# A change to a kernel

A Trainium2 kernel in raw Bass. Each change is traced through the code before it is run; then its result is given, and at the end why.

## The inputs

From the reference program:

~~~python
kernel_name = 'mk_macaron_d1_jaxref_r4_230e6f'
~~~

The reference program's inputs, by name, type and shape:

~~~text
L0_attn_X: float32 [1, 4096, 256]
L0_attn_Wq: float32 [256, 256]
L0_attn_Wk: float32 [256, 256]
L0_attn_Wv: float32 [256, 256]
L0_attn_Wo: float32 [256, 256]
L0_attn_We: float32 [32, 256]
L0_ffn_w_gate: float32 [704, 256]
L0_ffn_w_up: float32 [704, 256]
L0_ffn_w_down: float32 [256, 704]
~~~

## The kernel

This version passes the check below. Parts that the changes do not touch are left out, as marked.

~~~python
from contextlib import ExitStack, contextmanager
import numpy as np
import concourse.bass as bass
from concourse import mybir
F32 = mybir.dt.float32
F32R = mybir.dt.float32r
I32 = mybir.dt.int32
ALU = mybir.AluOpType
ACT = mybir.ActivationFunctionType
AX = mybir.AxisListType
P = 128
T = 4096
TT = T // P
D = 256
KD = D // P
H = 16
# ... lines 17 to 23 left out
QB = 512
NQB = T // QB
# ... lines 26 to 28 left out
HEADS = 2
STEPS = H // HEADS * NQB
# ... lines 31 to 56 left out
def has_next(b):
    return not isinstance(b, int) or b + 1 < NQB
# ... lines 59 to 71 left out
def weights_phase(nc, sem, weights, ident, x_all, x_in, stats, out_w):
    wg, wu, wd, wq, wk, wv, wo, we = weights
    with ExitStack() as ctx:
# ... lines 75 to 78 left out
        raw = [sb(f"raw{m}", [P, width]) for m, width in enumerate(WIDTH)]
        xn = [sb(f"w_xn{m}", [P, width]) for m, width in enumerate(WIDTH)]
        step_sb = [sb(f"w_step{m}", [P, width]) for m, width in enumerate(WIDTH)]
        scale_sb = [sb(f"w_scale{m}", [P, nb]) for m, nb in enumerate(NB)]
# ... lines 83 to 88 left out
        inv = [small_ps[:, n * 96:n * 96 + nb] for n, nb in enumerate(NB)]
# ... lines 90 to 95 left out
        X_LOADS = 4
# ... lines 97 to 102 left out
        for m, name in enumerate(["q", "k", "v", "o"]):
            turns = [(raw_attn[m][:, r, k * P:(k + 1) * P], P, k * D + r * P) for k in range(KD) for r in range(KD)]
            units.append((3 + m, turns, KD * D, out_w[name + "_hi"].rearrange("p a b -> p (a b)"), out_w[name + "_lo"].rearrange("p a b -> p (a b)")))
        turns = [(raw_e[:, k * P:(k + 1) * P], DE, k * DE) for k in range(KD)]
        units.append((7, turns, KD * DE, out_w["e_hi"][:, :, 0:DE], out_w["e_lo"][:, :, 0:DE]))
        def gate_up_units(m, tiles, col):
            for k in range(KD):
                turns = [(raw[m][:, t * D + k * P:t * D + (k + 1) * P], P, t * P) for t in range(tiles)]
                cols = slice(col, col + tiles * P)
                units.append((m, turns, tiles * P, out_w["gu_hi"][:, k, cols], out_w["gu_lo"][:, k, cols]))
        def down_units():
            for k in range(0, KI, 4):
                n = min(4, KI - k)
                turns = [(raw[2][:, r * IP + (k + j) * P:r * IP + (k + j + 1) * P], P, j * D + r * P) for j in range(n) for r in range(KD)]
                units.append((2, turns, n * D, out_w["d_hi"][:, k:k + n, :].rearrange("p a b -> p (a b)"), out_w["d_lo"][:, k:k + n, :].rearrange("p a b -> p (a b)")))
# ... lines 118 to 123 left out
        with nc.Block() as block:
            @block.sync
            def _(sp):
# ... lines 127 to 134 left out
                for c in range(X_LOADS):
                    tiles = slice(c * TT // X_LOADS, (c + 1) * TT // X_LOADS)
                    sp.dma_start(x_all[:, tiles, :], xv[:, tiles, :]).then_inc(x_loaded[c], 16)
            @block.gpsimd
            def _(pool):
                pool.memset(ident[:, :], 0.0).then_inc(ident_ready, 1)
                pool.wait_ge(ident_ready, 1)
                pool.affine_select(out=ident[:, :], in_=ident[:, :], compare_op=ALU.not_equal, fill=1.0,
                                   base=0, pattern=[[-1, P]], channel_multiplier=1).then_inc(ident_ready, 1)
# ... lines 144 to 162 left out
            def _(dve):
# ... lines 164 to 209 left out
            def _(pe):
                pe.wait_ge(ident_ready, 2)
                for u, (m, turns, *_) in enumerate(units):
                    if m < 2:
                        pe.wait_ge(w_back, m + 1)
                    elif m == 2:
# ... lines 216 to 224 left out
            def _(act):
                for m, w in enumerate([wq, wk, wv, wo]):
# ... lines 227 to 273 left out
def ffn_phase(nc, sem, tag, x_all, norm, ident, reload, w, out, saves, x_spill):
    stats, mean, var, tmp, rstd, root = norm
    with ExitStack() as ctx:
# ... lines 277 to 324 left out
        with nc.Block() as block:
            @block.sync
            def _(sp):
                if out is not None:
# ... lines 329 to 342 left out
            def _(pool):
# ... lines 344 to 366 left out
            def _(dve):
# ... lines 368 to 391 left out
                def statistics(t):
                    if out is None:
# ... lines 394 to 476 left out
                if out is None:
                    dve.wait_ge(stats_ready, TT)
            @block.scalar
            def _(act):
# ... lines 481 to 543 left out
            def _(pe):
# ... lines 545 to 561 left out
                def turn_h(t, n):
# ... lines 563 to 568 left out
                    elif not is_first(t):
# ... lines 570 to 582 left out
                if reload is not None:
# ... lines 584 to 620 left out
class Queries:
    COARSE = (3, 2)
    def __init__(self, sem, slots, late_slots, scratch):
        self.scratch = scratch
        take = iter([slots[:, n * QB:(n + 1) * QB] for n in range(slots.shape[1] // QB)] + late_slots)
        self.coarse = [[next(take) for _ in range(count)] for count in self.COARSE]
        self.cross = [next(take) for _ in range(2)]
# ... lines 628 to 631 left out
        self.coarse_loaded = [[sem(f"coarse_queries{head}_{n}") for n in range(count)] for head, count in enumerate(self.COARSE)]
        self.cross_loaded = [sem(f"cross_queries{n}") for n in range(2)]
        self.low_loaded = [[sem(f"low_queries{head}_{n}") for n in range(2)] for head in range(HEADS)]
# ... lines 635 to 651 left out
def head_of(s, head):
    return s // NQB * HEADS + head
def tokens(s):
    return slice(s % NQB * QB, (s % NQB + 1) * QB)
# ... lines 656 to 676 left out
def projection_phase(nc, sem, x_all, norm, ident, w, area, v_all, scratch, x_spilled, first, slots):
    stats, mean, var, tmp, rstd, root = norm
    with ExitStack() as ctx:
# ... lines 680 to 698 left out
        for b in range(NQB):
            OUT.append(OUT[-1] + len(PROD) + (len(V_BANKS) if b < NQB - KEPT else 0))
        def store(eng, b, slot, part):
            n, cols = b % 2, slice(b * QB, (b + 1) * QB)
            rows = (s_hi if part == "hi" else s_lo)[n][:, slot, :].bitcast(F32)
            if slot < 4:
                place = int((part == "lo") == (slot >= 2))
                dst = scratch["qk"[slot // 2]][slot % 2 * P:(slot % 2 + 1) * P, place, cols]
            else:
                place = int(part == "lo")
                dst, rows = scratch["c_key" if slot == 4 else "c_query"][place * DE:(place + 1) * DE, cols], rows[0:DE, :]
            eng.dma_start(dst, rows).then_inc(saved[n], 16)
        with nc.Block() as block:
            @block.gpsimd
            def _(pool):
                pool.memset(slots[:, :].bitcast(F32), 0.0).then_inc(slots_filled, 1)
                pool.memset(v_all[:, :, :, DK:DK + 1], 1.0).then_inc(slots_filled, 1)
            @block.sync
            def _(sp):
                def body(b, n):
                    for slot in range(NS):
                        sp.wait_ge(hi_ready, NS * b + slot + 1)
                        sp.wait_ge(lo_ready, NS * b + slot + 1)
                        if b < NQB - 1:
                            store(sp, b, slot, "hi")
                        store(sp, b, slot, "lo")
                def wait_for_block(b):
                    sp.wait_ge(saved[b % 2], 16 * SAVES * (b // 2 + 1))
                for b in range(NQB):
# ... lines 728 to 735 left out
                    elif b in (3, 5):
# ... lines 737 to 741 left out
                for n in range(2):
                    sp.wait_ge(saved[n], 16 * SAVES * NQB // 2)
                sp.wait_ge(x_spilled, 16 * TT)
            @block.vector
            def _(dve):
# ... lines 747 to 760 left out
                def body(b, n):
# ... lines 762 to 765 left out
                    for i, (bank, scale, slot) in enumerate(SPLITS):
# ... lines 767 to 769 left out
                        dve.scalar_tensor_tensor(out=s_lo[n][:, slot, :], in0=out_ps[:, bank, :], scalar=scale, in1=s_hi[n][:, slot, :].bitcast(F32),
# ... lines 771 to 773 left out
                for b in range(NQB):
                    body(b, b % 2)
            @block.scalar
            def _(act):
# ... lines 778 to 784 left out
                def body(b, n):
                    if b >= 2:
                        act.wait_ge(saved[n], 8 * SAVES * (b - n))
                    for i, (bank, scale, slot) in enumerate(SPLITS):
# ... lines 789 to 791 left out
                        if slot == 5:
                            act.wait_ge(lo_ready, NS * b + 5)
                        act.activation(s_hi[n][:, slot, :], out_ps[:, bank, :], ACT.Copy, scale=scale).then_inc(hi_ready, 1)
                        if b == NQB - 1:
                            act.wait_ge(hi_ready, NS * b + i + 1)
                            store(act, b, slot, "hi")
                    if b >= NQB - KEPT:
                        return
                    for v, bank in enumerate(V_BANKS):
                        act.wait_ge(out_ready, OUT[b] + len(PROD) + 1 + v)
                        for i in range(2):
                            last = act.activation(v_all[:, :, b * QT + 2 * v + i, 0:DK],
                                                  out_ps[:, bank, i * D:(i + 1) * D].rearrange("p (h i) -> p h i", h=H), ACT.Copy)
                        last.then_inc(v_copied, 1)
                x_hi(0, 0)
                for b in range(NQB):
                    body(b, b % 2)
            @block.tensor
            def _(pe):
                def turn(b):
                    pe.wait_ge(xh_ready, b + 1)
                    if not is_first(b):
                        pe.wait_ge(xlo_ready, b)
                    for k in range(KD):
                        for j in range(QT):
                            last = pe.transpose(xt_ps[:, k, j * P:(j + 1) * P], xh[:, j, k * P:(k + 1) * P], ident[:, :])
                    last.then_inc(xt_ready, 1)
                def body(b, n):
                    pe.wait_ge(xlo_ready, b + 1)
                    for name, col, bank in PROD:
                        if bank == NEXT_AFTER and has_next(b):
                            turn(b + 1)
                        if not is_first(b):
                            pe.wait_ge(lo_ready, NS * (b - 1) + SPLIT_BY[bank])
                            if bank == V_BANKS[1] and b <= NQB - KEPT:
                                pe.wait_ge(v_copied, 2 * b)
                        cols = slice(col, col + P)
                        for k in range(KD):
                            last = three_products(pe, out_ps[:, bank, :], w[name + "_hi"][:, k, cols], w[name + "_lo"][:, k, cols],
                                                  xt_hi[n][:, k, :], xt_lo[n][:, k, :], k == 0, k == KD - 1)
                        last.then_inc(out_ready, 1)
                    if b >= NQB - KEPT:
                        return
                    for v, bank in enumerate(V_BANKS):
                        if v == 1:
                            pe.wait_ge(lo_ready, NS * b + SPLIT_BY[bank])
                        for i in range(2):
                            tok = slice((2 * v + i) * P, (2 * v + i + 1) * P)
                            for k in range(KD):
                                last = three_products(pe, out_ps[:, bank, i * D:(i + 1) * D], xt_hi[n][:, k, tok], xt_lo[n][:, k, tok],
                                                      w["v_hi"][:, k, :], w["v_lo"][:, k, :], k == 0, k == KD - 1)
                        last.then_inc(out_ready, 1)
                keep_running(pe, out_ps[:, V_BANKS[0], :], area[:, 0:P], area[:, 0:512], 15)
                turn(0)
                keep_running(pe, out_ps[:, V_BANKS[0], :], area[:, 0:P], area[:, 0:512], 8)
                for b in range(NQB):
                    body(b, b % KEPT)
                keep_running(pe, out_ps[:, V_BANKS[0], :], area[:, 0:P], area[:, 0:512], 32)
COARSE = 3
RING = 8
PAIRS = KT // 2
# ... lines 853 to 863 stand in the diff
            for r in range(2):
                if pattern[r][k] == "C":
                    wave.append((r, None, "coarse", products[r], count))
# ... lines 867 to 877 stand in the diff
GROUP_SEGMENTS, TILES_ENDED = group_of_waves()
# ... lines 879 to 884 stand in the diff
LOW_ROWS = M_ROW + 1 + DK
KEY_PIECES = 5
class Sums:
    ROWS = DK + 1
    BOTH = 32 + DK + 1
    def __init__(self, nc, ctx, sem, inverses, at):
        sb = lambda name, shape: ctx.enter_context(nc.sbuf_tensor(name, shape, F32))
        self.at = at
        self.ot, self.half = sb("ot", [2 * 32 + self.BOTH, QB]), sb("half", [self.BOTH, QB])
        self.total = sb("total", [self.BOTH, QB])
        self.few, self.wide = sb("few", [HEADS * DK, QB // DK]), sb("wide", [32 + DK, QB])
        self.inverses = inverses
        self.ot_ready, self.moved, self.total_ready = sem("ot_ready"), sem("ot_moved"), sem("total_ready")
        self.few_loaded, self.inv_ready, self.inv_saved = sem("few_loaded"), sem("inv_ready"), sem("inv_saved")
        self.spread, self.result_ready, self.stored, self.late_stored = sem("spread"), sem("result_ready"), sem("stored"), sem("late_stored")
    def copy_sum(self, sp, s):
        sp.wait_ge(self.total_ready, s + 1)
        for head in range(HEADS):
            row = 32 * head + DK
            sp.dma_start(self.few[channels(head), :], self.total[row:row + 1, :]).then_inc(self.few_loaded, 16)
    def save_inverse(self, sp, s):
        sp.wait_ge(self.inv_ready, s + 1)
        sp.dma_start(self.inverses[bass.ds(s, 1), :].rearrange("s (p c) -> (s p) c", p=HEADS * DK), self.few[:, :]).then_inc(self.inv_saved, 16)
    def spread_inverse(self, sp, s):
        sp.wait_ge(self.inv_saved, 16 * (s + 1))
        for head in range(HEADS):
            sp.dma_start(self.wide[32 * head:32 * head + DK, :],
                         self.inverses[bass.ds(s, 1), head * QB:(head + 1) * QB].to_broadcast([DK, QB])).then_inc(self.spread, 16)
    def store(self, sp, s, stored):
        for head in range(HEADS):
            first = head_of(s, head) * DK % P
            sp.dma_start(self.at[first:first + DK, head_of(s, head) * DK // P, tokens(s)], self.wide[32 * head:32 * head + DK, :]).then_inc(stored, 16)
    def add_halves(self, eng, s):
        eng.wait_ge(self.ot_ready, s + 2)
        eng.tensor_copy(self.half[:, :], self.ot[2 * 32:2 * 32 + self.BOTH, :]).then_inc(self.moved, 1)
        eng.wait_ge(self.moved, s + 1)
        eng.tensor_tensor(self.total[:, :], self.ot[0:self.BOTH, :], self.half[:, :], ALU.add).then_inc(self.total_ready, 1)
    def invert(self, eng, s):
        eng.wait_ge(self.few_loaded, 16 * HEADS * (s + 1))
        eng.reciprocal(self.few[:, :], self.few[:, :]).then_inc(self.inv_ready, 1)
    def multiply(self, eng, s):
        eng.wait_ge(self.spread, 16 * HEADS * (s + 1))
        eng.tensor_tensor(self.wide[:, :], self.total[0:32 + DK, :], self.wide[:, :], ALU.mult).then_inc(self.result_ready, 1)
def attention_phase(nc, sem, ident, v_all, scratch, sums, first_keys, probs, reload, first, area, second_low, parts, w):
    with ExitStack() as ctx:
        sb = lambda name, shape, dt=F32: ctx.enter_context(nc.sbuf_tensor(name, shape, dt))
        key_a = [first_keys[0], sb("key_a1", [P, T // 2], F32R)]
        key_low = [[first_keys[1], sb("key_b1", [P, T // 2], F32R)], [second_low, sb("key_d1", [P, T // 2], F32R)]]
        key_c = area[:, 2 * QB:2 * QB + T // 2]
        queries = first.queries
        tops = [sb(f"tops{n}", [P, HEADS * QT, KB]) for n in range(2)]
        neg_max = [sb(f"neg_max{n}", [P, HEADS * QT], F32R) for n in range(2)]
        fine = [ctx.enter_context(nc.psum_tensor(f"fine{n}", [P, 2, QB], F32)) for n in range(2)]
        coarse = [ctx.enter_context(nc.psum_tensor(f"coarse{n}", [P, 512], F32)) for n in range(COARSE)]
        o_ps = ctx.enter_context(nc.psum_tensor("o_ps", [P, QB], F32))
        first_banks = [fine[0][:, 0, :]] + [bank[:, :] for bank in coarse]
        idle_banks = [fine[0][:, 1, :], fine[1][:, 0, :], fine[1][:, 1, :], o_ps[:, :]]
        v_banks = [fine[1][:, n, :] for n in range(2)]
# ... lines 943 to 951 left out
        m_loaded = [[sem(f"m_loaded{head}_{n}") for n in range(2)] for head in range(HEADS)]
        late_v, late_copied, part_ready = sem("late_v"), sem("late_copied"), sem("part_ready")
        table_loaded, negated = sem("table_loaded"), sem("negated")
        fine_ready, probs_ready, pv_done = sem("fine_ready"), sem("probs_ready"), sem("pv_done")
        coarse_ready, tops_ready, neg_ready = sem("coarse_ready"), sem("tops_ready"), sem("neg_ready")
        TILES = 2 * HEADS * PAIRS
        P_LEAD, V_LEAD = 2 * TILES_IN_GROUP, 4
        C_DMAS, K_DMAS, LOW_KEYS_DMAS, M_DMAS = [16 * 4, 16 * 2], 16 * 2, 16 * 8, 16 * 2 * QT
        LATE = KEPT * QT // 2
        LATE_BLOCKS = sorted(range(NQB - KEPT, NQB), key=lambda b: b % KEPT < IN_AT)
# ... lines 962 to 964 left out
        def steps(body):
            for s in range(STEPS):
                body(s, s % 2, s // NQB % 2)
        def coarse_bank(t, idx):
            return coarse[(UNITS * t + idx + 1) % COARSE][:, :]
        def of_unit(idx):
            head, rest = divmod(idx, QT * KB)
            return head, rest // KB
        def ring(g, slot):
            return (SLOTS * g + slot) % RING
        with nc.Block() as block:
            @block.gpsimd
            def _(pool):
# ... lines 978 to 980 left out
                        if n == 0 and head == 0:
                            pool.wait_ge(late_v, QT // 2)
                        for r in range(2):
                            link(pool.memset(key_low[head][n][half_rows(r, M_ROW, 1), :].bitcast(F32), 1.0))
                link(pool.memset(sums.wide[:, :], 0.0))
                def negate(s):
                    n = s % 2
                    pool.wait_ge(queries.low_loaded[0][n], queries.LOW_DMAS * (s // 2 + 1))
                    pool.wait_ge(m_loaded[0][n], M_DMAS * (s // 2 + 1))
                    both = slice(0, HALF + LOW_ROWS)
                    pool.tensor_scalar(queries.negated[n][both, :], queries.low[0][n][both, :].bitcast(F32), -1.0, 1.0, ALU.mult, ALU.mult).then_inc(negated, 1)
                pool.wait_ge(late_copied, LATE)
                negate(0)
                for s in range(STEPS):
                    if s > 0:
                        sums.add_halves(pool, s - 1)
                    if s + 1 < STEPS:
                        negate(s + 1)
                    if s > 0:
                        sums.multiply(pool, s - 1)
                pool.wait_ge(part_ready, KD)
                pool.tensor_tensor(parts[1], sums.at[:, :, tokens(0)], parts[0].bitcast(F32), ALU.subtract).then_inc(part_ready, 1)
            @block.sync
            def _(sp):
                def load_low_keys(n, pair, head, high):
                    for r in range(2):
                        rows = channels(pair * HEADS + head)
                        if high:
                            sp.dma_start(in_blocks(key_low[head][n][half_rows(r, M_ROW + 1, DK), :]), every_other(scratch["k"][rows, 0, :], r)).then_inc(low_keys_loaded[n], 16)
                        else:
                            sp.dma_start(in_blocks(key_low[head][n][half_rows(r, 0, M_ROW), :]),
                                         every_other(scratch["k"][rows].rearrange("d two t -> (d two) t"), r)).then_inc(low_keys_loaded[n], 16)
                def load_keys(n, pair):
                    rows = slice(pair * HEADS * DK, (pair + 1) * HEADS * DK)
                    for r in range(2):
                        sp.dma_start(in_blocks(key_a[n][half_rows(r, DE, HEADS * DK), :]), every_other(scratch["k"][rows, 0, :], r)).then_inc(k_loaded[n], 16)
                def load_max(s, head):
                    n = s % 2
                    sp.wait_ge(neg_ready, HEADS * s + head + 1)
                    with nc.allow_non_contiguous_dma(reason="the maxima lie one to a partition"):
                        for r in range(2):
                            for j in range(QT):
                                sp.dma_start(queries.low[head][n][half_rows(r, M_ROW, 1), j * P:(j + 1) * P].bitcast(F32),
                                             neg_max[n][:, head * QT + j:head * QT + j + 1].bitcast(F32)).then_inc(m_loaded[head][n], 16)
                for j in range(PIECES - 2, PIECES):
                    for r in range(2):
                        first.load_keys(sp, j, r)
                for head in range(HEADS):
                    queries.load_low(sp, 0, head)
                for high in range(2):
                    load_low_keys(0, 0, 1, high)
                sp.wait_ge(late_v, QT // 2)
                for high in range(2):
                    load_low_keys(0, 0, 0, high)
# ... lines 1035 to 1041 stand in the diff
                        if s > 0:
                            queries.load_cross(sp, s + 1)
                    if s + 2 < STEPS:
                        for head in range(HEADS):
                            queries.load_coarse(sp, s + 2, head)
                    if s + 1 < STEPS:
                        load_max(s + 1, 0)
                    if s > 0:
                        sums.copy_sum(sp, s - 1)
                        sums.save_inverse(sp, s - 1)
                        if s > 1:
                            sp.wait_ge(sums.stored, 16 * HEADS * (s - 1))
                        sums.spread_inverse(sp, s - 1)
                        sp.wait_ge(sums.result_ready, s)
                        sums.store(sp, s - 1, sums.stored)
                    pair, piece = divmod(s, NQB)
                    if pair + 1 < H // HEADS and piece < KEY_PIECES:
                        if piece < KEY_PIECES - 1:
                            load_low_keys((pair + 1) % 2, pair + 1, piece // 2, piece % 2)
                        else:
                            load_keys((pair + 1) % 2, pair + 1)
                    if s in (2, 3):
                        load_positions(sp, key_a[1], 0, 0, DE, s - 2, c_loaded[1])
                    if s + 1 < STEPS:
                        load_max(s + 1, 1)
                for s in range(STEPS):
                    step(s)
                    part = s - (STEPS - NQB + 1)
                    if 0 <= part < len(reload):
                        for dst, src, loaded in reload[part]:
                            sp.dma_start(dst, src).then_inc(loaded, 16)
            @block.tensor
            def _(pe):
                def first_scores(i):
                    for n in (i, i + 1):
                        if n >= len(first_banks):
                            pe.wait_ge(tops_ready, n - len(first_banks) + 1)
                    for n in (i, i + 1):
                        t, head, q, r, kb = prologue[n]
                        coarse_product(first_banks[n % len(first_banks)], t, head, q, r, kb).then_inc(coarse_ready, 1)
                def first_v(n):
                    b, two = LATE_BLOCKS[n // (QT // 2)], n % (QT // 2)
                    if n >= len(v_banks):
                        pe.wait_ge(late_copied, n - len(v_banks) + 1)
                    for i in range(2):
                        tok = slice((2 * two + i) * P, (2 * two + i + 1) * P)
                        for k in range(KD):
                            last = three_products(pe, v_banks[n % 2][:, i * D:(i + 1) * D], first.xt_hi[b % KEPT][:, k, tok], first.xt_lo[b % KEPT][:, k, tok],
                                                  w["v_hi"][:, k, :], w["v_lo"][:, k, :], k == 0, k == KD - 1)
                    last.then_inc(late_v, 1)
                def coarse_product(bank, t, head, q, r, kb):
                    rows = half_rows(r, 0, A_ROWS + head * DK)
                    return pe.matmul(bank, queries.coarse[head][t % queries.COARSE[head]][rows, q * P:(q + 1) * P],
                                     key_a[t // NQB % 2][rows, kb * 512:(kb + 1) * 512], start=True, stop=True)
                def wait_for_coarse_queries(t, head):
                    count = queries.COARSE[head]
                    pe.wait_ge(queries.coarse_loaded[head][t % count], queries.COARSE_DMAS * (t // count + 1))
                def wait_for_unit(t, idx):
                    if idx % (QT * KB) == 0:
                        wait_for_coarse_queries(t, idx // (QT * KB))
                    if idx == 0 and t % NQB == 0:
                        pair = t // NQB
                        if pair == 1:
                            pe.wait_ge(c_loaded[1], C_DMAS[1])
                        pe.wait_ge(k_loaded[pair % 2], K_DMAS * ((pair + 1) // 2))
                    pe.wait_ge(tops_ready, UNITS * t + idx - COARSE + 1)
                def score_chunk(s, half, kp, slot, pair, r, what, at):
                    cols = slice(pair * P, (pair + 1) * P)
                    if what == "low":
                        rows = half_rows(r, 0, M_ROW + 1)
                        keys, query = key_low[0][kp][rows, cols], queries.low[0][half][rows, :]
                    elif what == "keys":
                        rows = half_rows(r, 0, A_ROWS)
                        keys, query = key_a[kp][rows, cols], queries.coarse[0][s % queries.COARSE[0]][rows, :]
                    elif what == "cross":
                        rows = half_rows(r, 0, HALF)
                        keys, query = key_c[rows, cols], queries.cross[half][rows, :]
                    else:
# ... lines 1120 to 1127 stand in the diff
                        for head in range(HEADS):
                            kt, part = 2 * (2 * g + which) + r, HEADS * r + head
                            last = pe.matmul(o_ps[32 * part:32 * part + DK + 1, :], v_all[:, head_of(s, head), kt, :], probs[:, ring(g, HEADS * head + which), r, :],
                                             start=g == 0 and which == 0, stop=g == NG - 1 and which == 1)
                    last.then_inc(pv_done, 1)
                pe.sem_inc(pv_done, V_LEAD)
                for j in range(PIECES - 2):
                    pe.wait_ge(first.keys_loaded[j], first.KEY_DMAS)
                for t, head in ((0, 0), (0, 1), (1, 0)):
                    wait_for_coarse_queries(t, head)
                done = 0
                for i in range(0, UNITS + AHEAD, 2):
                    if i in FIRST_USE:
                        pe.wait_ge(first.keys_loaded[prologue[i][4]], first.KEY_DMAS)
                    first_scores(i)
                    if i // 2 in V_AFTER:
                        first_v(done)
                        done += 1
                    elif i // 2 > V_AFTER[-1]:
                        if i // 2 == V_AFTER[-1] + 1:
                            pe.wait_ge(late_copied, LATE)
                        for _ in range(PER_PAIR):
                            for quarter, bank in enumerate(idle_banks):
                                rows = slice(quarter * 32, (quarter + 1) * 32)
                                pe.matmul(bank, key_a[0][rows, 0:P], key_a[0][rows, 0:512], start=True, stop=True)
                pe.wait_ge(late_copied, LATE)
                pe.wait_ge(c_loaded[0], C_DMAS[0])
                pe.wait_ge(filled, 9)
                pe.wait_ge(tops_ready, FINE_FREE)
                def body(s, half, kp):
                    count = s // 2 + 1
                    pe.wait_ge(queries.cross_loaded[half], queries.CROSS_DMAS * count)
                    if s % NQB == 0:
                        pe.wait_ge(low_keys_loaded[kp], LOW_KEYS_DMAS * (s // NQB // 2 + 1))
                    for g in range(NG):
                        unit = AHEAD + UNITS_IN_GROUP * g
                        t = s + 1 if unit < UNITS else s + 2
                        for which, waves in enumerate(GROUP_SEGMENTS):
                            for wave in waves:
                                for r, slot, what, at, order in wave:
                                    if slot is None:
                                        if t < STEPS:
                                            idx = unit % UNITS + order
                                            wait_for_unit(t, idx)
# ... lines 1172 to 1180 stand in the diff
                                            pe.wait_ge(m_loaded[0][half], M_DMAS * count)
                                        elif what == "old":
                                            pe.wait_ge(negated, s + 1)
                                        elif what == "new":
                                            pe.wait_ge(queries.low_loaded[1][half], queries.LOW_DMAS * count)
                                            pe.wait_ge(m_loaded[1][half], M_DMAS * count)
                                    last = score_chunk(s, half, kp, slot, 2 * g + slot % 2, r, what, at)
                                    if at == len(PARTS[slot // HEADS]) - 1:
                                        last.then_inc(fine_ready, 1)
                            if g > 0:
                                times_v(s, g - 1, which)
# ... lines 1192 to 1202 stand in the diff
                        act.wait_ge(sums.total_ready, s)
                    act.activation(sums.ot[:, :], o_ps[0:2 * 32 + sums.BOTH, :], ACT.Copy).then_inc(sums.ot_ready, 1)
                def high_part(k):
                    act.wait_ge(sums.stored, 16 * HEADS * (STEPS - NQB + 1))
                    act.activation(parts[0][:, k, :], sums.at[:, k, tokens(0)], ACT.Copy).then_inc(part_ready, 1)
                def late_copy(n):
                    act.wait_ge(late_v, n + 1)
                    for i in range(2):
                        last = act.activation(v_all[:, :, LATE_BLOCKS[n // (QT // 2)] * QT + 2 * (n % (QT // 2)) + i, 0:DK],
                                              v_banks[n % 2][:, i * D:(i + 1) * D].rearrange("p (h i) -> p h i", h=H), ACT.Copy)
                    last.then_inc(late_copied, 1)
                for j in range(PIECES - 2, PIECES):
                    for r in range(2):
                        first.load_key_positions(act, j, r)
                for n in range(LATE):
                    late_copy(n)
                    if n < 2:
                        for r in range(2):
                            load_positions(act, key_c, n * DE, (1 - n) * DE, DE, r, c_loaded[0])
                    elif n == 2:
                        for s in range(2):
                            queries.load_cross(act, s)
                act.activation(sums.few[0:1, 0:1], ident[0:1, 0:1], ACT.Exp).then_inc(table_loaded, 1)
                act.wait_ge(table_loaded, 1)
                act.sem_inc(probs_ready, P_LEAD)
# ... lines 1228 to 1245 stand in the diff
                def reduce(t, idx):
                    if t < STEPS:
                        head, q = of_unit(idx)
                        dve.wait_ge(coarse_ready, UNITS * t + idx + 1)
                        dve.tensor_reduce(tops[t % 2][:, head * QT + q, idx % KB:idx % KB + 1], coarse_bank(t, idx), AX.X, ALU.max).then_inc(tops_ready, 1)
                def first_max(i):
                    t, head, q, r, kb = prologue[i]
                    dve.wait_ge(coarse_ready, i + 1)
                    dve.tensor_reduce(tops[t][:, head * QT + q, 2 * kb + r:2 * kb + r + 1], first_banks[i % len(first_banks)], AX.X, ALU.max).then_inc(tops_ready, 1)
                def max_rows(t, head, done):
                    if t < STEPS:
                        n, mine = t % 2, slice(head * QT, (head + 1) * QT)
                        dve.wait_ge(tops_ready, UNITS * t + done)
                        if t >= 2:
                            dve.wait_ge(m_loaded[head][n], M_DMAS * (t // 2))
                        dve.tensor_reduce(neg_max[n][:, mine], tops[n][:, mine, :], AX.X, ALU.max, negate=True).then_inc(neg_ready, 1)
                for i in range(UNITS + AHEAD):
                    first_max(i)
                    for head in range(HEADS):
                        if i == HEAD_DONE[head]:
                            max_rows(0, head, HEAD_DONE[head])
                def body(s, half, kp):
                    for idx in range(AHEAD, UNITS):
                        reduce(s + 1, idx)
                        if idx == QT * KB:
                            max_rows(s + 1, 0, QT * KB)
                        if idx == INVERT_AFTER and s > 0:
                            sums.invert(dve, s - 1)
                    for idx in range(AHEAD):
                        reduce(s + 2, idx)
                        if idx == 0:
                            max_rows(s + 1, 1, UNITS)
                steps(body)
def output_phase(nc, sem, x_all, norm, w, parts, reload, x_reload, sums, more):
    stats, at = norm[0], sums.at
    with ExitStack() as ctx:
        sb = lambda name, shape, dt=F32: ctx.enter_context(nc.sbuf_tensor(name, shape, dt))
        AT, Y = 4, 3
        at_hi, at_lo = [[sb(f"o_{part}{n}", [P, KD, QB], F32R) for n in range(AT)] for part in ("at_hi", "at_lo")]
        y_ps = [ctx.enter_context(nc.psum_tensor(f"o_y_ps{n}", [P, QT, D], F32)) for n in range(Y)]
        ahi_ready, alo_ready, y_ready, x_done, stats_done = sem("o_ahi_ready"), sem("o_alo_ready"), sem("o_y_ready"), sem("o_x_done"), sem("o_stats_done")
        LAST = STEPS - 1
        def low(eng, b):
            eng.wait_ge(ahi_ready, b)
            if b > AT:
                eng.wait_ge(y_ready, b - AT + 1)
            eng.tensor_tensor(at_lo[b % AT][:, :, :], at[:, :, tokens(b)], at_hi[b % AT][:, :, :].bitcast(F32), ALU.subtract).then_inc(alo_ready, 1)
        with nc.Block() as block:
            @block.sync
            def _(sp):
                sums.copy_sum(sp, LAST)
                sums.save_inverse(sp, LAST)
                sp.wait_ge(sums.stored, 16 * HEADS * LAST)
# ... lines 1299 to 1304 left out
            def _(act):
                act.wait_ge(sums.stored, 16 * HEADS * LAST)
                for b in range(1, NQB):
                    if b == NQB - 1:
# ... lines 1309 to 1311 left out
                    act.activation(at_hi[b % AT][:, :, :], at[:, :, tokens(b)], ACT.Copy).then_inc(ahi_ready, 1)
            @block.gpsimd
            def _(pool):
                pool.wait_ge(alo_ready, 1)
                pool.wait_ge(sums.total_ready, LAST + 1)
                for b in range(2, NQB):
                    low(pool, b)
            @block.tensor
            def _(pe):
                pe.wait_ge(*reload)
                for b in range(NQB):
# ... lines 1323 to 1334 left out
            def _(dve):
# ... lines 1336 to 1342 left out
                for b in range(NQB):
# ... lines 1344 to 1352 left out
                statistics(NQB - 1)
                dve.wait_ge(stats_done, TT)
def macaron_kernel(nc, x, wq, wk, wv, wo, we, w_gate, w_up, w_down, out):
    with ExitStack() as ctx:
        sem = lambda name: ctx.enter_context(nc.semaphore(name))
        def sbufs(stack, shapes):
            return {name: stack.enter_context(nc.sbuf_tensor(name, shape, dt)) for name, (shape, dt) in shapes.items()}
        FFN_W = {"gu_hi": ([P, KD, 2 * I], F32R), "gu_lo": ([P, KD, 2 * I], F32R), "d_hi": ([P, KI, D], F32R), "d_lo": ([P, KI, D], F32R)}
        OUT_W = {"o_hi": ([P, KD, D], F32R), "o_lo": ([P, KD, D], F32R)}
        ATTN_W = {f"{n}_{part}": ([P, KD, P if n == "e" else D], F32R) for n in "vqke" for part in ("hi", "lo")}
        dram = {name: nc.dram_tensor("saved_" + name, shape, F32, kind="Internal").ap() for name, (shape, dt) in {**FFN_W, **OUT_W}.items()}
        scratch = {name: nc.dram_tensor("scratch_" + name, [rows, T], F32, kind="Internal").ap()
                   for name, rows in [("c_key", 2 * DE), ("c_query", 2 * DE)]} | {n: nc.dram_tensor("scratch_" + n, [D, 2, T], F32, kind="Internal").ap() for n in "qk"} | {"inv_sums": nc.dram_tensor("scratch_inv_sums", [STEPS, HEADS * QB], F32, kind="Internal").ap()}
# ... lines 1366 to 1388 left out
        early_sb = sbufs(ctx, {"key_a0": ([P, T // 2], F32R), "slots": ([P, 10 * QB], F32R), "turned_x": ([P, IN_AT * 2 * KD * QB], F32R), "key_b0": ([P, T // 2], F32R)})
        queries = Queries(sem, early_sb["slots"], [area[:, cols] for cols in SLOTS_IN_AREA], scratch)
        first = First(sem, early_sb["key_a0"], queries, (early_sb["turned_x"], early_sb["key_b0"]), scratch)
        projection_phase(nc, sem, x_all, norm, ident, w, area, v_all, scratch, x_spilled, first, early_sb["slots"])
        at = early_sb["turned_x"][:, :].bitcast(F32).rearrange("p (k t) -> p k t", k=KD)
        both = ctx.enter_context(ExitStack())
        sums = Sums(nc, both, sem, scratch["inv_sums"], at)
        first_keys = [early_sb["key_a0"], early_sb["key_b0"]]
        again, early = {}, []
        for keys, part in zip(first_keys, ("hi", "lo")):
            cols = 0
            for n, (shape, dt), loaded in (("d_" + part, FFN_W["d_" + part], ffn_reload), ("o_" + part, OUT_W["o_" + part], o_reload)):
                again[n] = keys[:, cols:cols + shape[1] * shape[2]].rearrange("p (a b) -> p a b", a=shape[1])
                early.append((again[n].bitcast(F32), dram[n], loaded))
                cols += shape[1] * shape[2]
        probs = x_all[:, :, :].rearrange("p t d -> p (t d)").rearrange("p (i r q) -> p i r q", r=2, q=QB)
# ... lines 1405 to 1410 left out
        attention_phase(nc, sem, ident, v_all, scratch, sums, first_keys, probs, reload, first, area, second_low, parts, w)
        again.update({n: home[:, 0:KD * 2 * I].rearrange("p (a b) -> p a b", a=KD) for n, home in (("gu_hi", early_sb["slots"]), ("gu_lo", area))})
# ... lines 1413 to 1416 left out
def kernel(**inputs):
# ... lines 1418 to 1421 left out
    for name in INS:
        a = np.ascontiguousarray(inputs[name])
        arrays[f"in_{name}"] = a
        args.append(nc.dram_tensor(f"in_{name}", a.shape, mybir.dt.from_np(a.dtype), kind="ExternalInput").ap())
    args.append(nc.dram_tensor("out_x", (1, T, D), F32, kind="ExternalOutput").ap())
    macaron_kernel(nc, *args)
    return run_bass_kernel_spmd(nc, [arrays], core_ids=[0]).results[0]["out_x"]
~~~

## The check

Each version is built for the chip and then run in the instruction-level simulator with its race detector on. The run must end, and the outputs must be finite and agree with the reference within bounds. A version can fail by a data race, a semaphore race, a deadlock, NaN or inf, wrong values, a read of memory that it has not written, or a refusal by the build. The simulator fills memory that was never written with NaN and refuses most reads of bytes that still belong to an earlier tile.

## Change 1, to the kernel above

~~~diff
--- before.py
+++ after.py
@@ -853,11 +853,13 @@
 NG = PAIRS // 2
 UNITS = HEADS * QT * KB
 AHEAD = 16
-SEGMENTS = [("CffffffC", "fCfffffC"), ("CfCfff", "CffffC")]
+SEGMENTS = [("CfffffC", "ffffCfC"), ("CfffffC", "fCfCfff")]
+TILES_OF_SEGMENT = [(0, 3), (2, 1)]
 PARTS = [["keys", "cross", "low"], ["old", "new"]]
 def group_of_waves():
     segments, ended, products, count = [], [], [0, 0], 0
-    for head, pattern in enumerate(SEGMENTS):
+    for tiles, pattern in zip(TILES_OF_SEGMENT, SEGMENTS):
+        todo = [(slot, at) for slot in tiles for at in range(len(PARTS[slot // HEADS]))]
         waves, chunks = [], [0, 0]
         for k in range(max(len(half) for half in pattern)):
             wave = []
@@ -867,11 +869,11 @@
                     products[r] += 1
                     count += 1
                 else:
-                    which, at = divmod(chunks[r], len(PARTS[head]))
-                    wave.append((r, HEADS * head + which, PARTS[head][at], at, None))
+                    slot, at = todo[chunks[r]]
+                    wave.append((r, slot, PARTS[slot // HEADS][at], at, None))
                     chunks[r] += 1
             wave.sort(key=lambda item: item[1] is None or item[3] == 0)
-            ended += [(slot, r) for r, slot, what, at, order in wave if slot is not None and at == len(PARTS[head]) - 1]
+            ended += [(slot, r) for r, slot, what, at, order in wave if slot is not None and at == len(PARTS[slot // HEADS]) - 1]
             waves.append(wave)
         segments.append(waves)
     return segments, ended
@@ -879,6 +881,15 @@
 UNITS_IN_GROUP = sum(half.count("C") for pattern in SEGMENTS for half in pattern)
 SLOTS = 2 * HEADS
 TILES_IN_GROUP = 2 * SLOTS
+GROUP_BEFORE = 3
+def tiles_until(group, slot, r):
+    if group == NG * STEPS:
+        return TILES_IN_GROUP * group - 2 + [half for s, half in TILES_ENDED if s == slot].index(r) + 1
+    e = TILES_ENDED.index((slot, r))
+    missing = 2 if group > 0 else sum(s == GROUP_BEFORE for s, _ in TILES_ENDED[:e + 1])
+    return TILES_IN_GROUP * group + e + 1 - missing
+def tiles_of_slots(group, slots):
+    return max(tiles_until(group, slot, r) for slot, r in TILES_ENDED if slot in slots)
 INVERT_AFTER = 50
 A_ROWS = DE + DK
 M_ROW = 2 * DK
@@ -1035,7 +1046,8 @@
                 for head in range(HEADS):
                     load_max(0, head)
                 def step(s):
-                    sp.wait_ge(probs_ready, P_LEAD + TILES * s)
+                    if s > 0:
+                        sp.wait_ge(probs_ready, P_LEAD + tiles_of_slots(NG * s, [GROUP_BEFORE]))
                     if s + 1 < STEPS:
                         for head in range(HEADS):
                             queries.load_low(sp, s + 1, head)
@@ -1120,8 +1132,16 @@
                         rows = half_rows(r, 0, LOW_ROWS)
                         keys, query = (key_low[0][kp][rows, cols], queries.negated[half][rows, :]) if what == "old" else (key_low[1][kp][rows, cols], queries.low[1][half][rows, :])
                     return pe.matmul(fine[slot % 2][:, r, :], keys, query, start=what == "keys", stop=what in ("low", "new"), skip_group_check=what in PARTS[1])
+                def second_of_before(group, r, what, at):
+                    if at == 0:
+                        pe.wait_ge(probs_ready, P_LEAD + tiles_until(group - 1, 1, r))
+                    s, g = divmod(group - 1, NG)
+                    last = score_chunk(s, s % 2, s // NQB % 2, GROUP_BEFORE, 2 * g + 1, r, what, at)
+                    if at == len(PARTS[1]) - 1:
+                        last.then_inc(fine_ready, 1)
                 def times_v(s, g, which):
-                    pe.wait_ge(probs_ready, P_LEAD + TILES * s + TILES_IN_GROUP * (g + 1))
+                    group = NG * s + g
+                    pe.wait_ge(probs_ready, P_LEAD + (tiles_of_slots(group, [0, 2]) if which == 0 else tiles_of_slots(group + 1, [GROUP_BEFORE])))
                     if g == 0 and which == 0:
                         pe.wait_ge(sums.ot_ready, s + 1)
                     for r in range(2):
@@ -1172,9 +1192,17 @@
                                             head, q = of_unit(idx)
                                             coarse_product(coarse_bank(t, idx), t, head, q, r, at).then_inc(coarse_ready, 1)
                                         continue
-                                    if at == 0:
-                                        earlier = TILES_ENDED.index(((slot - 2) % SLOTS, r)) + 1 - (TILES_IN_GROUP if slot < 2 else 0)
-                                        pe.wait_ge(probs_ready, P_LEAD + TILES * s + TILES_IN_GROUP * g + earlier)
+                                    group = NG * s + g
+                                    if slot == GROUP_BEFORE:
+                                        if group > 0:
+                                            second_of_before(group, r, what, at)
+                                        continue
+                                    if at == 0 and slot == 0 and group > 0:
+                                        pe.wait_ge(probs_ready, P_LEAD + tiles_until(group - 1, 2, r))
+                                    elif at == 0 and slot == 2:
+                                        pe.wait_ge(probs_ready, P_LEAD + tiles_until(group, 0, r))
+                                    elif at == 0 and slot == 1 and group > 0:
+                                        pe.wait_ge(probs_ready, P_LEAD + tiles_until(group, GROUP_BEFORE, r))
                                     if g == 0 and slot % 2 == 0:
                                         if what == "low":
                                             pe.wait_ge(queries.low_loaded[0][half], queries.LOW_DMAS * count)
@@ -1192,11 +1220,17 @@
                             elif s > 0:
                                 times_v(s - 1, NG - 1, which)
                 steps(body)
+                for at, what in enumerate(PARTS[1]):
+                    for r in range(2):
+                        second_of_before(NG * STEPS, r, what, at)
                 for which in range(2):
                     times_v(STEPS - 1, NG - 1, which)
                 keep_running(pe, coarse[0][:, :], key_a[1][half_rows(0, 0, A_ROWS), 0:P], key_a[1][half_rows(0, 0, A_ROWS), 0:512], 10)
             @block.scalar
             def _(act):
+                def exp_of_tile(group, slot, r):
+                    act.wait_ge(fine_ready, tiles_until(group, slot, r))
+                    act.activation(probs[:, ring(group - (slot == GROUP_BEFORE), slot), r, :], fine[slot % 2][:, r, :], ACT.Exp).then_inc(probs_ready, 1)
                 def take_sums(s):
                     act.wait_ge(pv_done, V_LEAD + 2 * NG * (s + 1))
                     if s > 0:
@@ -1228,18 +1262,21 @@
                 act.sem_inc(sums.ot_ready, 1)
                 def body(s, half, kp):
                     for g in range(NG):
-                        started = set()
+                        started, group = set(), NG * s + g
                         for e, (slot, r) in enumerate(TILES_ENDED):
                             if slot < 2 and slot not in started:
-                                act.wait_ge(pv_done, 2 * (NG * s + g) + slot + 1)
+                                act.wait_ge(pv_done, 2 * group + slot + 1)
                                 started.add(slot)
-                            act.wait_ge(fine_ready, TILES * s + TILES_IN_GROUP * g + e + 1)
-                            act.activation(probs[:, ring(g, slot), r, :], fine[slot % 2][:, r, :], ACT.Exp).then_inc(probs_ready, 1)
+                            if slot != GROUP_BEFORE or group > 0:
+                                exp_of_tile(group, slot, r)
                             if g == 0 and e == TILES_IN_GROUP - 1 and s > 0:
                                 take_sums(s - 1)
                             if s == STEPS - 1 and g == 1 and e % SLOTS == SLOTS - 1:
                                 high_part(e // SLOTS)
                 steps(body)
+                for slot, r in TILES_ENDED:
+                    if slot == GROUP_BEFORE:
+                        exp_of_tile(NG * STEPS, slot, r)
                 take_sums(STEPS - 1)
             @block.vector
             def _(dve):
~~~

### Trace

1. The hunks, in order.
 - `SEGMENTS`, `TILES_OF_SEGMENT`, `group_of_waves`: new chunk order. The segments carry slots (0, 3) and then (2, 1).
 - `GROUP_BEFORE`, `tiles_until`, `tiles_of_slots`: counts for `fine_ready` and `probs_ready`. Slot 3 now runs one group late.
 - SP `step`: another `probs_ready` threshold, and none at s = 0.
 - PE `second_of_before` and `times_v`: banks `fine[1]`, ring of `probs`.
 - PE body: new waits per slot.
 - PE tail: the last group's slot 3.
 - ACT `exp_of_tile`, body and tail: the matching exponentials.

2. The waves by hand. Segment 0 has todo = 0 keys, 0 cross, 0 low, 3 old, 3 new.
 - r0 "CfffffC" and r1 "ffffCfC" each hold five f.
 - k2 ends (0,1), k3 ends (0,0), k5 ends (3,0) then (3,1).

 Segment 1 has todo = 2 old, 2 new, 1 keys, 1 cross, 1 low, with five f in each half.
 - k2 ends (2,0), (2,1); k5 ends (1,0); k6 ends (1,1).

 So `TILES_ENDED` = [(0,1),(0,0),(3,0),(3,1),(2,0),(2,1),(1,0),(1,1)]. The sort swaps no two enders. Each half has four C, so `UNITS_IN_GROUP` stays 8 and `products[r]` runs 0..3. Two C in one wave keep their count order, so `coarse_ready` still follows idx.

3. The counts. Group 0 omits slot 3. `tiles_until` gives (0,1)=1, (0,0)=2, (2,0)=3, (2,1)=4, (1,0)=5, (1,1)=6. Group 1 gives 7, 8, then (3,0)=9, (3,1)=10, up to 14. With G = NG*STEPS, the last ordinary group ends at 8G-2 and the tail gives 8G-1 and 8G. PE's tail loops `at` outside `r`, so r0 ends before r1, as the ACT tail expects. ACT walks the same list and skips slot 3 in group 0. The counts agree at both ends and in the middle.

4. Can a bank be overwritten before its exponential has read it? `fine[0]` carries slot 0, then slot 2. Slot 2 waits `tiles_until(group, 0, r)`; the next slot 0 waits `tiles_until(group - 1, 2, r)`. `fine[1]` carries slot 1 of group g, then slot 3 of g in group g+1, then slot 1 of g+1. `second_of_before` waits `tiles_until(group - 1, 1, r)`, and slot 1 waits `tiles_until(group, GROUP_BEFORE, r)`. All four are per r, hence per 2 KiB bank, which is the granularity that the Trainium skill's PSUM page requires. `P_LEAD` is the same offset that ACT adds with `sem_inc`.

5. Does slot 3 accumulate onto the right scores? "old" and "new" have start=False and add to what slot 1 left. `second_of_before` takes s, g from group-1 and pair 2*g+1, the pair of slot 1 there. Nothing starts `fine[1]` between them. The `has_written` bits remain set from slot 1's "keys", and ACT reads do not change them.

6. Group 0 drops the wait on `probs_ready` for slots 0 and 1. Who protects the prologue's use of these banks? Before `body`, PE waits `late_copied, LATE` (ACT reads of `v_banks`) and `tops_ready, FINE_FREE` (the prologue's scores). `FINE_FREE` is defined in a left-out line, but the old threshold, at or below `P_LEAD`, counted only ACT, so it covered no DVE read.

7. The ring of `probs`. Slot 0 of group g overwrites slot 0 of g-2, so `times_v(g-2, 0)` must be done: 2g-3 calls. ACT waits `pv_done` >= 2g+1, and with `V_LEAD` = 4 that is 2g-3 calls. Slot 1 waits for 2g-2 calls, ending with which=1 of g-2. Slot 2 follows slot 0's wait. The late slot 3 goes to `ring(group-1, 3)` and needs which=1 of g-3, 2g-4 calls, already covered by slot 0's wait in this group. In the tail it needs 2G-4 calls; ACT's last slot 1 wait was 2(G-1)+2-4 = 2G-4. It fits exactly. The global group in `ring` matches the local g in `times_v`, because NG = `PAIRS // 2` = 8 and 4*8 is a multiple of 8.

8. `times_v`: which=0 reads slots 0 and 2 and waits for the larger of their counts. which=1 reads slots 1 and 3 and waits for slot 3's count in group+1, which lies beyond slot 1's. For the last call group+1 = G, and only slot 3 is queried, so the special branch serves.

9. Deadlock? In group g, `times_v(g-1, 1)` stands after segment 1 and needs slot 3's exponentials, whose chunks were issued in segment 0. ACT's slot 0 needs `times_v(g-2, 0)`, issued in group g-1. `take_sums(s-1)` at e = 7 needs 16s calls, the last at the end of group 8s; PE then waits `ot_ready` = s+1 only in group 8s+1. SP step s waits for 64s+2 exponentials, reached in group 8s. What PE needs there (cross, low, both maxima for step s) was issued in SP step s-1 or earlier. DVE's invert at idx 50 lies after idx 32, on which `load_max(s+1, 0)` depends, so that order also closes.

10. Buffers that the late slot 3 still reads across a step: `low[1]`, `negated`, `key_low`. SP rewrites `low`, `cross`, `coarse` and key pieces only after `tiles_of_slots(NG*s, [3])`, which includes those exponentials. `coarse[0][(s+2)%3]` belonged to step s-1, whose "keys" are done. Pool's `negate(s+1)` follows `add_halves(s-1)`, hence `take_sums(s-1)`, hence slot 3. The reload at s = 57 overwrites `first_keys` buffers of parity 0, last used by step 55 and its late tile in step 56. This closes too.

11. SP step 0 now has no `probs_ready` wait. What did the wait cover? `load_coarse(sp, 2, 1)` writes `coarse[1][0]`, read in the prologue for t=0, head 1. Just before, `load_max(0, 1)` waits `neg_ready` 2; DVE raises that after `tops_ready` reached `HEAD_DONE[1]`, so those matmuls have finished. `coarse[0][2]` has no reader yet. `load_low(sp, 1, head)` writes `low[head][1]`, which PE first uses in step 1. The places of `low` and the contents of `area` stand in left-out lines (628 to 631, 1366 to 1388). A `low` slot lying over the v weights would lose the old wait's protection against `first_v` and rest on the `neg_ready` waits before step 0. The printed `pool.wait_ge(late_copied, LATE)` before `negate(0)` separately guards the writes to `negated`. No printed line shows `low[head][1]` on live bytes.

12. Remaining places: "old" and "new" waits at g == 0 fire on slot 2, which precedes slot 3 of that group. `high_part` fires at e = 3 and 7 outside the skipped branch, so k = 0 and 1 are both made. Every new function is defined before use, and no new operand shape appears.

13. Counts, banks, ring and step boundaries all close. The riskiest new access is the late slot 3 in `fine[1]` across a step, closed by the wait on `tiles_until(group - 1, 1, r)` and by SP's new threshold. The residue is step 0's early `load_low`, whose placement is not printed. The forecast is a pass, with a data race as the next possibility.

Verdict before the run: it passes the check (chance of passing: 84 in 100).

### Result

The version passed the check. It also gave the right result on a Trainium2 chip.

## Why change 1 passed

A near version deadlocked:

~~~text
DeadlockException: Deadlock detected!
simulate(): machine quiescent with 6 timeline(s) still parked — deadlock:
  Core 0: PL waits for an instruction of its own.
  The program has branches, so an instruction said to be still to come may never run.
  Core 0: PL is stuck at I-3693 (TensorTensor, kernel.py:1013): part_ready (Sem213) is 1 and must be >= 2. PL I-3693 (TensorTensor, kernel.py:1013) would add 1, but PL is stuck at it.
[cut]
~~~

From that version to this one:

~~~diff
--- before.py
+++ after.py
@@ -1265,12 +1265,9 @@
                         started, group = set(), NG * s + g
                         for e, (slot, r) in enumerate(TILES_ENDED):
-                            if slot == GROUP_BEFORE:
-                                if group > 0:
-                                    exp_of_tile(group, slot, r)
-                                continue
                             if slot < 2 and slot not in started:
                                 act.wait_ge(pv_done, 2 * group + slot + 1)
                                 started.add(slot)
-                            exp_of_tile(group, slot, r)
+                            if slot != GROUP_BEFORE or group > 0:
+                                exp_of_tile(group, slot, r)
                             if g == 0 and e == TILES_IN_GROUP - 1 and s > 0:
                                 take_sums(s - 1)
~~~

The place that breaks most easily is the ACT loop over `TILES_ENDED`, where slot 3 must be skipped in group 0 only, while the actions hung on an entry's index `e` still run.

`high_part` fires on `e % SLOTS == SLOTS - 1` with `SLOTS` = 4, so at e = 3 and e = 7. In the new order e = 3 is (3,1), a `GROUP_BEFORE` tile, and e = 7 is (1,1).

The near version ended its `GROUP_BEFORE` branch with `continue`. It still made the exponential, but jumped over the `high_part` test at e = 3. Only the call at e = 7 ran, so `part_ready` got one increment. The message shows exactly this: `part_ready (Sem213) is 1 and must be >= 2`, with Pool stuck at its final TensorTensor behind `pool.wait_ge(part_ready, KD)`, KD = 256/128 = 2.

The passing version has `if slot != GROUP_BEFORE or group > 0:` around `exp_of_tile` alone, so both k = 0 and k = 1 are produced. The `take_sums` test at e = 7 was unaffected in either version.

The deciding rule, that a wait needs as many increments as it counts, comes from the code and the message.

The trace in hindsight. Step 12 decided it: "`high_part` fires at e = 3 and 7 outside the skipped branch". That is exactly what the near version did not keep at e = 3, though step 13 named the late slot 3 in `fine[1]` as the riskiest access.

Step 7's counts hold: slot 1's wait of 2g+2 less `V_LEAD` 4 is 2g-2 calls, slot 0's wait of 2g+1 less 4 is 2g-3, and the tail's 2(G-1)+2-4 is 2G-4. 

Step 6 rested on the unprinted `FINE_FREE`, step 11 on the unprinted places of `low` and `area`. The pass settles step 11's doubt for the simulator's run; the chip run gave the right result, which does not exclude a rare race.

To carry over. When a loop entry becomes conditional or is reordered, check every action keyed to that entry's index, and count the increments that the waiting engine still gets.
